# A change to a kernel

A Trainium2 kernel in raw Bass. Each change is traced through the code before it is run; then its result is given, and at the end why.

## The inputs

From the reference program:

~~~python
kernel_name = 'mk_xattn_ffn_d1_seqx_r4_fa3e8d'
~~~

The reference program's inputs, by name, type and shape:

~~~text
x: float32 [8, 256, 512]
fside_S2_0: float32 [256]
ctx_2048: float32 [8, 256, 512]
L0_xattn_k: float32 [32, 512]
L0_ffn_gate_w: float32 [8, 512]
L0_ffn_shared_wg: float32 [704, 512]
L0_ffn_shared_wu: float32 [704, 512]
L0_ffn_shared_wd: float32 [512, 704]
L0_ffn_exp_wg: float32 [8, 352, 512]
L0_ffn_exp_wu: float32 [8, 352, 512]
L0_ffn_exp_wd: float32 [8, 512, 352]
~~~

## The kernel

This version passes the check below. Parts that the changes do not touch are left out, as marked.

~~~python
from contextlib import ExitStack
import concourse.bass as bass
from concourse import mybir
ALU = mybir.AluOpType
ACT = mybir.ActivationFunctionType
AX_X = mybir.AxisListType.X
F32 = mybir.dt.float32
F16 = mybir.dt.float16
I32 = mybir.dt.int32
U32 = mybir.dt.uint32
P = 128
B, S, L = 8, 256, 512
NH = 8
H = S // NH
LB = L // P
HG = 8
G = H // HG
RG = HG * NH
TG = B * RG
Q = TG // P
T = B * S
COLS = B * NH * NH
E = 8
FF = 352
FK = -(-FF // P)
SFF = 704
SM = -(-SFF // P)
HALF = SFF % P
SH_GU = LB * 2 * SFF
SH_W = SH_GU + SM * L
SH_PIECE = 1024
SH_PIECES = -(-SH_W // SH_PIECE)
EX_W = 2 * LB * FF + FK * L
EX_PARTS = 4
EX_PIECE = EX_W // EX_PARTS
# ... lines 36 to 41 left out
WS = 256.0
SLOTS = -(-TILES // RING) * RING
CONST_W = 4 * P + 20 + SLOTS + Q + 1
KREV = L + P
def xattn_moe(nc, x, ctx, ctx_hidden, skip, krev, gate_w, shared_w, expert_w, consts, table0, zeros, out):
    scaled = nc.dram_tensor("scaled_filters", [H, KREV], F32).ap()
    filters = bass.AP(scaled.tensor, 0, [[KREV, H], [1, P], [1, L]])
# ... lines 49 to 51 left out
    pair_rows = nc.dram_tensor("pair_rows", [TROWS, L], F32).ap()
    table = nc.dram_tensor("pair_table", [TROWS, 2], I32).ap()
    with ExitStack() as stack:
        def sb(name, shape, dt):
            return stack.enter_context(nc.sbuf_tensor(name, shape, dt))
        def sem(name):
            return stack.enter_context(nc.semaphore(name))
        ps = stack.enter_context(nc.psum_tensor("banks", [P, 8, 512], F32))
        arena = sb("arena", [P, E * EX_W], F32)
        place = [0]
        def carve(words):
            place[0] += words
            return arena[:, place[0] - words:place[0]]
# ... lines 65 to 70 left out
        filt_raw = [carve(L) for _ in range(2)]
        fh = [carve(L // 2).bitcast(F16) for _ in range(2)]
        fl = [carve(L // 2).bitcast(F16) for _ in range(2)]
        ctx_tok = carve(Q * L).rearrange("p (q l) -> p q l", q=Q)
        x_tok2 = carve(Q * L).rearrange("p (q l) -> p q l", q=Q)
        filt_all = prod[0:H, 0:KREV]
        place[0] = E * EX_W - SH_W
        shared_gu = carve(SH_GU)
        shared_d = carve(SH_W - SH_GU)
        gu_h, gu_l = shared_gu[:, 0:SH_GU // 2].bitcast(F16), shared_gu[:, SH_GU // 2:SH_GU].bitcast(F16)
        d_n = SH_W - SH_GU
        d_h, d_l = shared_d[:, 0:d_n // 2].bitcast(F16), shared_d[:, d_n // 2:d_n].bitcast(F16)
        experts = arena[:, :].bitcast(F16)
        x_tok = [sb(f"x_tok{i}", [P, Q, L], F32) for i in range(2)] + [x_tok2]
        normed = sb("normed", [P, Q, L], F32)
        mixT = sb("mixT", [P, LB * TG], F32)
        xfh = sb("xfh", [P, LB, TG], F16)
        xfl = sb("xfl", [P, LB, TG], F16)
        silu = sb("silu", [P, 512], F32)
        hm = sb("hm", [P, 512], F32)
        skipped = hm
        hTh = sb("hTh", [P, SM, TG], F16)
        hTl = sb("hTl", [P, SM, TG], F16)
# ... lines 94 to 99 stand in the diff
        iota8 = con[:, 4 * P:4 * P + 8]
        minus_half = con[:, 4 * P + 8:4 * P + 12]
        first_row = con[:, 4 * P + 12:4 * P + 20]
        tile_no = con[0:1, 4 * P + 20:4 * P + 20 + SLOTS]
        part_no = con[:, CONST_W - 1:CONST_W]
        row_base = con[:, 4 * P + 20 + SLOTS:CONST_W - 1]
# ... lines 106 to 121 left out
        rank = sb("rank", [P, Q, E], F32)
# ... lines 123 to 134 left out
        past, past_n = (mixT[0:1, EX_PIECE + i * SLOTS * E:EX_PIECE + (i + 1) * SLOTS * E]
                        .rearrange("p (t e) -> p t e", e=E) for i in range(2))
        t_start = mixT[0:1, EX_PIECE + 2 * SLOTS * E:EX_PIECE + 2 * SLOTS * E + SLOTS]
# ... lines 138 to 150 left out
        small_in = sem("small_in")
        x_in = [sem(f"x_in{g}") for g in range(G)]
        ctx_in = [sem(f"ctx_in{g}") for g in range(G)]
        cT_in = [sem(f"cT_in{g}") for g in range(G)]
        filt_all_in = sem("filt_all_in")
        filt_scaled = sem("filt_scaled")
# ... lines 157 to 162 stand in the diff
        rows_sent = sem("rows_sent")
        pads_sent = sem("pads_sent")
        pairs_stored = sem("pairs_stored")
        ids_in = [sem(f"ids_in{i}") for i in range(RING)]
        rows_in = [sem(f"rows_in{i}") for i in range(RING)]
        added = sem("added")
# ... lines 169 to 175 left out
        mix_done = sem("mix_done")
# ... lines 177 to 198 left out
        gu_ready = sem("gu_ready")
        silu_ready = sem("silu_ready")
        hm_done = sem("hm_done")
        hh_ready = sem("hh_ready")
        hl_ready = sem("hl_ready")
        down_ready = sem("down_ready")
        base_ready = sem("base_ready")
        piece_h = sem("piece_h")
        shared_l = sem("shared_l")
        piece_l = sem("piece_l")
# ... lines 209 to 224 left out
        bank = [ps[:, i, :] for i in range(8)]
        GATE, UP = bank[4], bank[5]
        def turns_of(name, g):
# ... lines 228 to 232 left out
            elif name == "out":
                for q in range(Q):
                    yield x1_done, Q * g + q + 1
            elif name == "xf":
                for q in range(Q):
                    yield xfl_ready, Q * g + q + 1
                yield score_ready, g + 1
            elif name == "rank":
# ... lines 241 to 249 stand in the diff
            return bank[6 + (n + k) % 2]
        def backwards(v):
            return bass.AP(v.tensor, v.offset + L - 1, [v.ap[0], [-1, L]])
        def heads(v):
            return v.rearrange("p (a r) -> p a r", r=RG)
        def shared_width(i):
            return min(SH_PIECE, SH_W - i * SH_PIECE) if isinstance(i, int) else SH_PIECE
        def shared_piece(i, down, gate_up):
            down_pieces = d_n // SH_PIECE
            if isinstance(i, int) and i < down_pieces:
                return down[:, i * SH_PIECE:(i + 1) * SH_PIECE]
            return gate_up[:, bass.ds((i - down_pieces) * SH_PIECE, shared_width(i))]
# ... lines 262 to 268 stand in the diff
            def load_filter(s, par):
                sp.dma_start(filt_raw[par], filters[bass.ds(s, 1), :, :].rearrange("o p l -> (o p) l")
                             ).then_inc(filt_in[par], 16)
            def next_filter(s, par):
                sp.wait_ge(fl_ready, s - 1)
                load_filter(s, par)
            def load_rows(dst, src, done):
                for b2 in range(2):
                    sp.dma_start(dst[b2 * RG:(b2 + 1) * RG, :, :],
                                 src.rearrange("(q t) r l -> t r q l", t=2)[b2]).then_inc(done, 16)
# ... lines 279 to 283 left out
            def store(dst, src, done):
                for b2 in range(2):
                    sp.dma_start(dst.rearrange("(q t) r l -> t r q l", t=2)[b2],
                                 src[b2 * RG:(b2 + 1) * RG, :, :]).then_inc(done, 16)
            def load_shared(i, par):
                sp.dma_start(stage[par][:, 0:SH_PIECE], shared_w[:, bass.ds(i * SH_PIECE, SH_PIECE)]
                             ).then_inc(stage_in[par], 16)
            def next_shared(i, par):
# ... lines 292 to 302 stand in the diff
            sp.dma_start(filt_all, krev).then_inc(filt_all_in, 16)
            load_hidden(0)
            sp.dma_start(skip_col[:], skip).then_inc(small_in, 16)
            sp.dma_start(gate_raw[:], gate_w).then_inc(small_in, 16)
            load_rows(ctx_tok, ctx_rows[0], ctx_in[0])
# ... lines 308 to 319 left out
            for g in range(G):
                s0 = g * HG
# ... lines 322 to 326 left out
                elif g < G - 1:
# ... lines 328 to 331 left out
                    sp.wait_ge(mix_done, HG * g)
                    load_hidden(g + 1)
                if g > 0:
                    if g == 1:
                        sp.wait_ge(shared_l, SH_PIECES)
                    elif g == 2:
                        sp.wait_ge(rows_sent, 16 * 2 * Q)
# ... lines 339 to 346 left out
                with sp.Fori(0, 2 if g < G - 1 else 1) as j:
# ... lines 348 to 351 left out
                if 0 < g < G - 1:
                    sp.wait_ge(base_ready, Q * g)
                    store(out_rows[g - 1], x_tok[(g - 1) % 3], base_stored)
            sp.wait_ge(rows_sent, 16 * 2 * Q * 2)
            load_piece(0, 0)
# ... lines 357 to 366 stand in the diff
                load_expert(e)
            def load_tile(t, slot):
                r = sp.value_load(tile_row[0:1, bass.ds(t, 1)], min_val=0, max_val=TROWS - P)
                sp.dma_start(xg[slot], pair_rows[bass.ds(r, P), :]).then_inc(rows_in[slot], 16)
                sp.dma_start(ids[slot][:], table[bass.ds(r, P), :]).then_inc(ids_in[slot], 16)
            sp.wait_ge(tiles_ready, 1)
            sp.wait_ge(pads_sent, 16 * E)
            sp.wait_ge(rows_sent, 16 * 2 * Q * G)
# ... lines 375 to 377 left out
            load_expert(E - 1)
            sp.wait_ge(base_ready, Q * G)
            store(out_rows[G - 1], x_tok[(G - 1) % 3], base_stored)
            with sp.Fori(0, TILES // RING - 1) as j:
# ... lines 382 to 391 left out
        def _(pool):
            def outer(s, h, g, par):
                v = heads(vT[g % 2])[:, :, bass.ds(h * NH, NH)]
                c = heads(cT[g % 2])[:, :, bass.ds(h * NH, NH)]
                shape = [P, LB * B, NH, NH]
                nc.gpsimd.tensor_tensor(kv[par].rearrange("p (a i j) -> p a i j", i=NH, j=NH),
# ... lines 398 to 402 left out
            def place(q, k):
                return bass.IndirectOffsetOnAxis(ap=row[:, q, k:k + 1], axis=0)
            def send_rows(g):
                pool.wait_ge(pair_ready, g + 1)
                if g < G - 1:
                    pool.wait_ge(rows_kept, 16 * (g + 1))
                for q in range(Q):
                    for k in range(2):
                        nc.gpsimd.indirect_dma_start(out=pair_rows, out_offset=place(q, k), in_=kept[g][:, q, :],
                                                     in_offset=None).then_inc(rows_sent, 16)
            def send_pads():
                for e in range(E):
                    behind = bass.IndirectOffsetOnAxis(ap=pad_row[:, e:e + 1], axis=0)
# ... lines 416 to 422 left out
            def filter_low(s, par):
                pool.wait_ge(fh_ready, s + 1)
                nc.gpsimd.tensor_tensor(fl[par], backwards(filt_raw[par]), fh[par], ALU.subtract).then_inc(fl_ready, 1)
            def piece(i, par):
                width = shared_width(i)
                pool.wait_ge(piece_h, i + 1)
                nc.gpsimd.tensor_tensor(shared_piece(i, d_l, gu_l), stage[par][:, 0:width], shared_piece(i, d_h, gu_h),
                                        ALU.subtract).then_inc(shared_l, 1)
# ... lines 431 to 438 left out
            piece(0, 0)
            for g in range(G):
                s0 = g * HG
# ... lines 442 to 445 left out
                if g == 0:
                    piece(1, 1)
# ... lines 448 to 450 left out
                if g == 0:
                    piece(2, 0)
                elif g >= 2:
                    send_pairs()
                with pool.Fori(0, 2) as j:
                    for u in range(2):
                        pool.wait_ge(kvl_ready, s0 + 3 + 2 * j + u)
                        outer(s0 + 4 + 2 * j + u, 4 + 2 * j + u, g, u)
                        if g == 0:
                            piece(3 + 2 * j + u, (1 + u) % 2)
# ... lines 461 to 463 left out
                if g < G - 1:
                    pool.wait_ge(tokT_done, Q * (g + 2))
                    pool.wait_ge(cT_in[g + 1], 16)
                    for h in range(2):
                        pool.wait_ge(kvl_ready, s0 + HG + h - 1)
                        outer(s0 + HG + h, h, g + 1, h)
                        filter_low(s0 + HG + h, h)
                if g == 0:
# ... lines 472 to 480 stand in the diff
            send_pairs()
            def add_tile(t, slot):
                pool.wait_ge(r_y, t + 1)
                if not isinstance(t, int) or t > 0:
                    pool.wait_ge(added, 16 * t)
                pool.sem_inc(pool_passed, 1)
                pool.wait_ge(base_stored, 32 * G)
                nc.gpsimd.indirect_dma_start(
                    out=out, out_offset=bass.IndirectOffsetOnAxis(ap=ids[slot][:, 0:1], axis=0),
                    in_=yg[slot], in_offset=None, compute_op=ALU.add).then_inc(added, 16)
            add_tile(0, 0)
            with pool.Fori(0, (TILES - 3) // RING) as j:
# ... lines 493 to 497 left out
        def _(pe):
            turn = [0]
            def take():
                k = turn[0]
                turn[0] += 1
# ... lines 503 to 510 stand in the diff
                    last = nc.tensor.matmul(dst, wl, xh, start=False, stop=(k == n - 1))
                return last
            def convolve(s, par, first=False):
                pe.wait_ge(kvl_ready, s + 1)
                pe.wait_ge(fl_ready, s + 1)
                for n in range(LB):
                    if not first:
                        pe.wait_ge(prod_done, LB * s - LB + 1 + n)
                    last = split_products(
                        bank[n],
                        lambda m: (fh[par][:, (n - m) * P:(n - m + 1) * P], fl[par][:, (n - m) * P:(n - m + 1) * P]),
                        lambda m: (kvh[par][:, m * COLS:(m + 1) * COLS], kvl[par][:, m * COLS:(m + 1) * COLS]), n + 1)
                    last.then_inc(conv_ready, 1)
            def transpose_tile(dst, src, done):
                for lb in range(LB):
                    last = nc.tensor.transpose(dst[:, lb * P:(lb + 1) * P], src(lb), ident)
                last.then_inc(done, 1)
# ... lines 528 to 536 left out
            def mix_out(g):
                pe.wait_ge(mix_done, HG * (g + 1))
                for q in range(Q):
                    transpose_tile(take(), lambda lb: mixT[:, lb * TG + q * P:lb * TG + (q + 1) * P], outT_ready)
            def normed_out(g, q):
                t = take()
                pe.wait_ge(xf_ready, Q * g + q + 1)
                transpose_tile(t, lambda lb: normed[:, q, lb * P:(lb + 1) * P], xfT_ready)
            def logits(g):
# ... lines 546 to 548 left out
                for q in range(Q):
                    last = split_products(
# ... lines 551 to 553 left out
                last.then_inc(logit_ready, 1)
            def ranks(g):
                t = take()
                pe.wait_ge(picked_ready, g + 1)
                for q in range(Q + 1):
                    for k in range(q):
                        last = nc.tensor.matmul(t[:, q * E:(q + 1) * E], ones, picked[:, k, :],
                                                start=(k == 0), stop=(k == Q - 1))
                    if q < Q:
                        nc.tensor.matmul(t[:, q * E:(q + 1) * E], before, picked[:, q, :], start=(q == 0), stop=True)
                last.then_inc(rank_ready, 1)
            def gate_up(g, m, banks=(GATE, UP), ahead=0):
                pe.wait_ge(hm_done, SM * g + m + 1 - ahead)
                if g > 0:
                    pe.wait_ge(base_ready, Q * g)
                for half, dst in enumerate(banks[0:1] if half_tile(m) else banks):
                    def weights(lb):
                        c = bass.ds(lb * 2 * SFF + half * (SFF - HALF) + m * P, P)
                        return gu_h[:, c], gu_l[:, c]
# ... lines 573 to 587 stand in the diff
            skip_sum(0, 0)
            skip_sum(0, 1)
            for g in range(G):
                s0 = g * HG
                convolve(s0, 0, first=(g == 0))
                if g == 1:
                    for q in range(Q):
                        skip_sum(1, q)
                if g > 0:
                    mix_out(g - 1)
                convolve(s0 + 1, 1)
                if g == 1:
                    pe.wait_ge(shared_l, SH_PIECES)
                if g > 0:
                    normed_out(g - 1, 0)
                    normed_out(g - 1, 1)
# ... lines 604 to 607 left out
                if g > 0:
                    normed_out(g - 1, 2)
                    normed_out(g - 1, 3)
# ... lines 611 to 613 left out
                    prepare(1)
                convolve(s0 + 3, 1)
                if g > 0:
                    gate_up(g - 1, 1)
                with pe.Fori(0, 2) as j:
                    for u in range(2):
# ... lines 620 to 628 stand in the diff
                    skip_sum(g + 1, 0)
                    down(g - 1, 2)
                    skip_sum(g + 1, 1)
# ... lines 632 to 644 stand in the diff
            def need_of(t):
                return pe.value_load(tile_need[0:1, t:t + 1], min_val=EX_PARTS, max_val=E * EX_PARTS)
            pe.wait_ge(prod_done, LB * H)
            pairs_of_banks = ((GATE, UP), (bank[0], bank[1]))
            gate_up(G - 1, 0)
            ranks(G - 1)
            with pe.Fori(0, (SM - 2) // 2) as j:
                for u in range(2):
                    gate_up(G - 1, 1 + 2 * j + u, pairs_of_banks[(1 + u) % 2], 1)
            gate_up(G - 1, SM - 1, pairs_of_banks[(SM - 1) % 2], 1)
            def tile_in(t, slot, n):
                pe.wait_ge(rows_in[slot], 16 * n)
                transpose_tile(bank[2], lambda lb: xg[slot][:, lb * P:(lb + 1) * P], r_xT)
# ... lines 658 to 664 left out
            def tile_gate_up(t, par, w):
                pe.wait_ge(r_xl, t + 1)
                for half in range(2):
                    last = split_products(
                        bank[half][:, 0:FF],
                        lambda lb: (xgh[par][:, lb * P:(lb + 1) * P], xgl[par][:, lb * P:(lb + 1) * P]),
                        lambda lb: (experts[:, bass.ds(w + (half * LB + lb) * FF, FF)],
                                    experts[:, bass.ds(w + EX_W + (half * LB + lb) * FF, FF)]), LB)
                last.then_inc(r_gu, 1)
            def tile_hidden(t):
                pe.wait_ge(r_hm, t + 1)
                for k in range(FK):
                    c = min(k * P, FF - P)
                    last = nc.tensor.transpose(bank[3][:, k * P:(k + 1) * P], hm[:, c:c + P], ident)
                last.then_inc(r_hT, 1)
            def tile_down(t, w):
                pe.wait_ge(r_hl, t + 1)
                if not isinstance(t, int) or t > 0:
                    pe.wait_ge(r_y, t)
                last = split_products(
                    bank[4],
                    lambda k: (hgh[:, k * P:(k + 1) * P], hgl[:, k * P:(k + 1) * P]),
                    lambda k: (experts[:, bass.ds(w + 2 * LB * FF + k * L, L)],
                               experts[:, bass.ds(w + EX_W + 2 * LB * FF + k * L, L)]), FK)
                last.then_inc(r_down, 1)
            pe.wait_ge(piece_l, first_need)
# ... lines 691 to 693 left out
            for t in range(1, RING + 1):
                w, need = weights_of(t), need_of(t)
                pe.wait_ge(piece_l, need)
# ... lines 697 to 702 left out
            pe.wait_ge(piece_l, E * EX_PARTS)
            with pe.Fori(1, (TILES - 3) // RING) as j:
# ... lines 705 to 718 left out
        def _(act):
            def high_parts(s, par, n, reuse=True):
                act.wait_ge(filt_in[par], 16 * n)
                if reuse:
                    act.wait_ge(conv_ready, LB * s - LB)
                nc.scalar.activation(fh[par], backwards(filt_raw[par]), ACT.Copy).then_inc(fh_ready, 1)
                act.wait_ge(kv_ready, s + 1)
                nc.scalar.activation(kvh[par], kv[par], ACT.Copy).then_inc(kvh_ready, 1)
            def layer_norm(src, done):
                for q in range(Q):
                    nc.scalar.activation(normed[:, q, :], src[:, q, :], ACT.Identity, bias=shift[:, q:q + 1],
                                         scale=rstd[:, q:q + 1]).then_inc(done, 1)
# ... lines 731 to 738 left out
            def turned(g):
                if g >= 2:
                    act.wait_ge(mix_done, HG * (g - 1))
# ... lines 742 to 749 left out
            def normed_high(g, tiles=range(Q)):
                if g > 0:
                    act.wait_ge(gu_ready, SM * g)
                for q in tiles:
                    act.wait_ge(xfT_ready, Q * g + q + 1)
                    nc.scalar.copy(xfh[:, :, q * P:(q + 1) * P],
                                   turn_bank("xf", g, q).rearrange("p (a t) -> p a t", a=LB)).then_inc(xfh_ready, 1)
            def scores(g):
                act.wait_ge(logit_ready, g + 1)
                nc.scalar.activation(score[:], turn_bank("xf", g, Q)[:, 0:Q * E].rearrange("p (q e) -> p q e", e=E),
                                     ACT.Sigmoid, scale=1 / WS).then_inc(score_ready, 1)
            def gated(g, m, gate=GATE):
                act.wait_ge(gu_ready, SM * g + m + 1)
                p = slice(0, HALF if half_tile(m) else P)
                nc.scalar.activation(silu[p, :], gate[p, :], ACT.Silu, scale=1 / WS).then_inc(silu_ready, 1)
                act.wait_ge(hm_done, SM * g + m + 2)
# ... lines 766 to 784 stand in the diff
            nc.scalar.activation(gate_h[:], gate_raw[:], ACT.Copy, scale=WS).then_inc(gate_split_h, 1)
            values(0)
            turned(0)
            high_parts(0, 0, 1, reuse=False)
            for g in range(G):
                s0 = g * HG
                high_parts(s0 + 1, 1, s0 // 2 + 1, reuse=(g > 0))
                if g == 0:
                    shared(0, 0, 1)
                high_parts(s0 + 2, 0, s0 // 2 + 2)
                if g == 0:
                    shared(1, 1, 1)
# ... lines 797 to 800 left out
                if g == 0:
                    values(1)
                    turned(1)
                    shared(2, 0, 2)
                else:
                    normed_high(g - 1, range(2, Q))
                    scores(g - 1)
                    gated(g - 1, 0)
                with act.Fori(0, 2) as j:
                    for u in range(2):
                        if g == 0:
                            shared(3 + 2 * j + u, (1 + u) % 2, j + 2 + u)
                        high_parts(s0 + 4 + 2 * j + u, u, s0 // 2 + 3 + j)
                        if g > 0:
                            gated(g - 1, 1 + 2 * j + u)
                if g > 0:
                    gated(g - 1, SM - 1)
                if g < G - 1:
                    if g > 0:
                        values(g + 1)
                        turned(g + 1)
                    high_parts(s0 + HG, 0, s0 // 2 + HG // 2 + 1)
                if g == 0:
# ... lines 824 to 842 stand in the diff
            act.wait_ge(base_stored, 32 * (G - 1))
            for e in range(E - 3, E):
                if e == E - 2:
                    tile_high(0, 0)
                elif e == E - 1:
                    act.wait_ge(down_ready, Q * G)
                expert(e)
            def tile_silu(t):
                act.wait_ge(r_gu, t + 1)
                nc.scalar.activation(silu[:, 0:FF], bank[0][:, 0:FF], ACT.Silu, scale=1 / WS).then_inc(r_silu, 1)
            def tile_out(t, slot, n):
                act.wait_ge(ids_in[slot], 16 * n)
                act.wait_ge(r_down, t + 1)
                if not isinstance(t, int) or t >= RING:
                    act.wait_ge(added, 16 * (t - RING + 1))
                nc.scalar.activation(yg[slot], bank[4], ACT.Copy, scale=ids[slot][:, 1:2].bitcast(F32)
                                     ).then_inc(r_y, 1)
            def tile_hidden_high(t):
                act.wait_ge(r_hT, t + 1)
                nc.scalar.copy(hgh, bank[3][:, 0:FK * P]).then_inc(r_hh, 1)
# ... lines 863 to 872 left out
            with act.Fori(1, (TILES - 3) // RING) as j:
# ... lines 874 to 887 left out
        def _(dve):
# ... lines 889 to 894 left out
            def low_parts(s, par):
                dve.wait_ge(kvh_ready, s + 1)
                nc.vector.tensor_tensor(kvl[par], kv[par], kvh[par], ALU.subtract).then_inc(kvl_ready, 1)
            def finish(s, h, g):
                products(s, h, g)
                total(s, h)
            def products(s, h, g):
                if not isinstance(s, int) or s > 0:
                    dve.wait_ge(mix_done, s)
                for n in range(LB):
                    dve.wait_ge(conv_ready, LB * s + n + 1)
                    c = heads(cT[g % 2])[:, n * B:(n + 1) * B, bass.ds(h * NH, NH)]
                    nc.vector.tensor_tensor(
                        prod[:, n * COLS:(n + 1) * COLS].rearrange("p (b i j) -> p b i j", i=NH, j=NH),
                        bank[n].rearrange("p (b i j) -> p b i j", i=NH, j=NH),
                        c[:, :, :, None].to_broadcast([P, B, NH, NH]), ALU.mult).then_inc(prod_done, 1)
            def total(s, h):
                dve.wait_ge(prod_done, LB * s + LB)
                nc.vector.tensor_reduce(heads(mixT)[:, :, bass.ds(h * NH, NH)],
                                        prod.rearrange("p (a i j) -> p a j i", i=NH, j=NH), AX_X, ALU.add
                                        ).then_inc(mix_done, 1)
# ... lines 916 to 919 left out
            def shift_by(done):
                nc.vector.scalar_tensor_tensor(out=shift[:], in0=meanvar[:, :, 0], scalar=-1.0, in1=rstd[:],
                                               op0=ALU.mult, op1=ALU.mult).then_inc(done, 1)
# ... lines 923 to 943 left out
            def normed_low(g, tiles=range(Q)):
                for q in tiles:
                    dve.wait_ge(xfh_ready, Q * g + q + 1)
                    c = slice(q * P, (q + 1) * P)
                    nc.vector.tensor_tensor(xfl[:, :, c], turn_bank("xf", g, q).rearrange("p (a t) -> p a t", a=LB),
                                            xfh[:, :, c], ALU.subtract).then_inc(xfl_ready, 1)
# ... lines 950 to 962 left out
            def pairs(g):
                t = turn_bank("rank", g, 0)
                if g > 0:
                    dve.wait_ge(pairs_stored, 16 * 2 * Q * g)
                    dve.wait_ge(rows_sent, 16 * 2 * Q * g)
                dve.wait_ge(rank_ready, g + 1)
                link(nc.vector.tensor_tensor(rank[:], t[:, 0:Q * E].rearrange("p (q e) -> p q e", e=E),
                                             next_row[:, None, :].to_broadcast([P, Q, E]), ALU.add))
                nc.vector.tensor_tensor(next_row[:], next_row[:], t[:, Q * E:(Q + 1) * E], ALU.add
                                        ).then_inc(rank_used, 1)
                for k in range(2):
                    i = nc.vector.tensor_tensor(rankhot[:, :, k, :], onehot[:, :, k, :], rank[:], ALU.mult)
                    link(i)
                link(nc.vector.tensor_reduce(rowf[:], rankhot[:], AX_X, ALU.add))
                link(nc.vector.tensor_copy(row[:], rowf[:]),
                     nc.vector.tensor_scalar(pad_row[:], next_row[:], part_no, None, ALU.add),
                     nc.vector.tensor_scalar(tok_ids[:], row_base, float(RG * g), None, ALU.add),
                     nc.vector.tensor_tensor(wsum[:], top[:, :, 0], top[:, :, 1], ALU.add))
                link(nc.vector.tensor_scalar(wsum[:], wsum[:], 1e-20, None, ALU.add))
                link(nc.vector.reciprocal(winv[:], wsum[:]))
                link(nc.vector.tensor_tensor(wtop[:], top[:, :, 0:2], winv[:, :, None].to_broadcast([P, Q, 2]), ALU.mult))
                link(nc.vector.tensor_scalar(pair[:, :, :, 1].bitcast(F32), wtop[:], ROUTE_SCALE / WS, None, ALU.mult),
                     nc.vector.tensor_copy(pair[:, :, 0, 0], tok_ids[:]))
                nc.vector.tensor_copy(pair[:, :, 1, 0], tok_ids[:]).then_inc(pair_ready, 1)
            def tile_table():
# ... lines 988 to 1001 left out
                link(nc.vector.tensor_tensor(t_row[:], t_row[:], t_start, ALU.subtract),
                     nc.vector.tensor_scalar(tile_w[:], t_exp[:], float(E - 1), float(2 * EX_W), ALU.min, ALU.mult))
                link(nc.vector.tensor_scalar(t_exp[:], t_exp[:], float(E - 1), None, ALU.min))
                link(nc.vector.tensor_scalar(tile_need[:], t_exp[:], float(EX_PARTS), float(EX_PARTS), ALU.mult, ALU.add))
                nc.vector.tensor_scalar(tile_row[:], t_row[:], float(E * EROWS // P), float(P), ALU.min, ALU.mult
                                        ).then_inc(tiles_ready, 1)
            def gated(g, m, up=UP):
                dve.wait_ge(silu_ready, SM * g + m + 1)
                if not isinstance(m, int) or SM * g + m > 0:
                    dve.wait_ge(hl_ready, SM * g + m)
                p = slice(0, HALF if half_tile(m) else P)
                if half_tile(m):
                    up = GATE[HALF:2 * HALF, :]
                nc.vector.scalar_tensor_tensor(out=hm[p, :], in0=up, scalar=1 / WS, in1=silu[p, :], op0=ALU.mult,
                                               op1=ALU.mult).then_inc(hm_done, 1)
                dve.wait_ge(hh_ready, SM * g + m + 1)
                one = "p o t -> p (o t)"
                nc.vector.tensor_tensor(hTl[p, bass.ds(m, 1), :].rearrange(one), hm[p, :],
                                        hTh[p, bass.ds(m, 1), :].rearrange(one), ALU.subtract).then_inc(hl_ready, 1)
            def add_shared(g, q):
                dve.wait_ge(down_ready, Q * g + q + 1)
                r = x_tok[g % 3][:, q, :]
                nc.vector.scalar_tensor_tensor(out=r, in0=bank[4 + q % 2], scalar=1 / WS, in1=r, op0=ALU.mult,
                                               op1=ALU.add).then_inc(base_ready, 1)
            def mixed(g):
                for q in range(Q):
                    dve.wait_ge(outT_ready, Q * g + q + 1)
                    r = x_tok[g % 3][:, q, :]
                    nc.vector.scalar_tensor_tensor(out=r, in0=turn_bank("out", g, q), scalar=1 / WS, in1=r,
# ... lines 1031 to 1048 stand in the diff
            dve.wait_ge(const_in, 16)
            nc.vector.tensor_copy(next_row[:], first_row).then_inc(hm_done, 1)
            dve.wait_ge(gate_split_h, 1)
            nc.vector.scalar_tensor_tensor(out=gate_l[:], in0=gate_raw[:], scalar=WS, in1=gate_h[:], op0=ALU.mult,
                                           op1=ALU.subtract).then_inc(gate_split_l, 1)
            skip_product(0, 0)
# ... lines 1055 to 1058 left out
            for g in range(G):
                s0 = g * HG
                low_parts(s0 + 1, 1)
                products(s0, 0, g)
                if g == 0:
                    total(s0, 0)
                else:
                    if g == 1:
# ... lines 1067 to 1072 stand in the diff
                    normed_low(g - 1, range(0, 2))
                total(s0 + 1, 1)
                if g == 0:
                    skip_term(0, 2)
                    skip_term(0, 3)
                    values(1)
                else:
                    low_parts(s0 + 3, 1)
                    normed_low(g - 1, range(2, Q))
# ... lines 1082 to 1084 left out
                if g > 0:
                    pick(g - 1)
                    gated(g - 1, 0)
                with dve.Fori(0, 2) as j:
                    for u in range(2):
# ... lines 1090 to 1092 left out
                        if g > 0:
                            gated(g - 1, 1 + 2 * j + u)
                if g == 0:
                    low_parts(s0 + HG, 0)
                finish(s0 + HG - 1, HG - 1, g)
                if g == 0:
                    skip_product(1, 0)
                    skip_term(1, 0)
# ... lines 1101 to 1108 stand in the diff
                    add_shared(g - 1, 0)
                    add_shared(g - 1, 1)
                    skip_product(g + 1, 0)
                    skip_term(g + 1, 0)
                    add_shared(g - 1, 2)
                    skip_term(g + 1, 1)
                    skip_term(g + 1, 2)
# ... lines 1116 to 1139 stand in the diff
                    tile_table()
            def tile_low(t, par):
                dve.wait_ge(r_xh, t + 1)
                nc.vector.tensor_tensor(xgl[par], bank[2], xgh[par], ALU.subtract).then_inc(r_xl, 1)
            for e in range(E - 3, E):
                if e == E - 2:
                    tile_low(0, 0)
                expert(e)
# ... lines 1148 to 1150 left out
            def tile_gated(t):
                dve.wait_ge(r_silu, t + 1)
                nc.vector.scalar_tensor_tensor(out=hm[:, 0:FF], in0=bank[1][:, 0:FF], scalar=1 / WS,
                                               in1=silu[:, 0:FF], op0=ALU.mult, op1=ALU.mult).then_inc(r_hm, 1)
            def tile_hidden_low(t):
                dve.wait_ge(r_hh, t + 1)
                nc.vector.tensor_tensor(hgl, bank[3][:, 0:FK * P], hgh, ALU.subtract).then_inc(r_hl, 1)
# ... lines 1158 to 1160 left out
            with dve.Fori(0, (TILES - 3) // 2) as j:
# ... lines 1162 to 1171 left out
def constants():
# ... lines 1173 to 1188 left out
    return con, table, np.zeros((P, L), np.float32)
def kernel(x, fside_S2_0, ctx_2048, L0_xattn_k, L0_ffn_gate_w, L0_ffn_shared_wg, L0_ffn_shared_wu, L0_ffn_shared_wd,
# ... lines 1191 to 1194 left out
    def rows(w, n):
# ... lines 1196 to 1209 left out
    last = np.concatenate([np.zeros((E, L, FK * P - FF), ed.dtype), ed[:, :, whole:]], -1)
    ed = np.concatenate([ed[:, :, 0:whole], last], -1)
    t = lambda w: np.swapaxes(w, -1, -2)
    arrays = {
# ... lines 1214 to 1217 left out
        "gate_w": rows(a["gate"].T, LB),
        "shared_w": padded(np.concatenate([rows(sd, SM), rows(gu, LB)], -1), SH_PIECES * SH_PIECE),
        "expert_w": np.concatenate([rows(t(a["eg"]), LB), rows(t(a["eu"]), LB), rows(t(ed), FK)], -1),
# ... lines 1221 to 1225 left out
    out = nc.dram_tensor("out", (T + P, L), F32, kind="ExternalOutput").ap()
    xattn_moe(nc, *args, out)
    r = run_bass_kernel_spmd(nc, [arrays], core_ids=[0])
    return r.results[0]["out"][0:T].reshape(B, S, L)
~~~

## The check

Each version is built for the chip and then run in the instruction-level simulator with its race detector on. The run must end, and the outputs must be finite and agree with the reference within bounds. A version can fail by a data race, a semaphore race, a deadlock, NaN or inf, wrong values, a read of memory that it has not written, or a refusal by the build. The simulator fills memory that was never written with NaN and refuses most reads of bytes that still belong to an earlier tile.

## Change 1, to the kernel above

~~~diff
--- before.py
+++ after.py
@@ -94,6 +94,11 @@
         stages = sb("stages", [P, 2 * EX_PIECE], F32)
         stage = [stages[:, 0:EX_PIECE], stages[:, EX_PIECE:2 * EX_PIECE],
                  x_tok[1].rearrange("p q l -> p (q l)")[:, 0:EX_PIECE], mixT[:, 0:EX_PIECE]]
+        early = [e * EX_W + EX_W for e in range(3)]
+        def raw_piece(e, c):
+            if isinstance(e, int) and 1 <= e <= 2:
+                return arena[:, early[e] + c * EX_PIECE:early[e] + (c + 1) * EX_PIECE]
+            return stage[c]
         kept = [stages[:, 0:Q * L].rearrange("p (q l) -> p q l", q=Q)] * 2 + [ctx_tok, normed]
         con = sb("con", [P, CONST_W], F32)
         ident, block8, before, ones = (con[:, i * P:(i + 1) * P] for i in range(4))
@@ -157,6 +162,7 @@
         filt_stored = sem("filt_stored")
         filt_in = [sem(f"filt_in{i}") for i in range(2)]
         stage_in = [sem(f"stage_in{i}") for i in range(RING)]
+        early_in = [[sem(f"early_in{e}{c}") for c in range(EX_PARTS)] for e in range(1, 3)]
         init_done = sem("init_done")
         base_stored = sem("base_stored")
         rows_kept = sem("rows_kept")
@@ -241,9 +247,10 @@
                 yield rank_used, g + 1
         turn_order = [("prep", 0)]
         for g in range(G):
-            turn_order += [("out", g - 1), ("xf", g - 1), ("rank", g - 1)] if g > 0 else []
+            turn_order += [("out", g - 1), ("xf", g - 1)] if g > 0 else []
+            turn_order += [("rank", g - 1)] if 0 < g < G - 1 else []
             turn_order += [("prep", g + 1)] if g < G - 1 else []
-        turn_order += [("out", G - 1), ("xf", G - 1), ("rank", G - 1)]
+        turn_order += [("out", G - 1), ("rank", G - 2), ("xf", G - 1), ("rank", G - 1)]
         turn_read = [t for name, g in turn_order for t in turns_of(name, g)]
         def turn_bank(name, g, k):
             n = sum(len(list(turns_of(*w))) for w in turn_order[:turn_order.index((name, g))])
@@ -262,7 +269,8 @@
         def half_tile(m):
             return isinstance(m, int) and m == 0
         def pieces_after(m):
-            return {1: [(3, 0), (3, 1)], 2: [(3, 2), (3, 3)], 3: [(4, 0), (4, 1)], SM - 1: [(4, 2), (4, 3)]}.get(m, [])
+            first = EX_PARTS * 2 + 3 * (m - 1)
+            return [divmod(i, EX_PARTS) for i in range(first, min(first + 3, EX_PARTS * 5)) if m > 0]
         block = stack.enter_context(nc.Block())
         @block.sync
         def _(sp):
@@ -292,11 +300,13 @@
                 sp.wait_ge(shared_l, i - 1)
                 load_shared(i, par)
             def load_piece(e, c):
-                sp.dma_start(stage[c], expert_w[bass.ds(e, 1), :, c * EX_PIECE:(c + 1) * EX_PIECE]
-                             .rearrange("e p n -> (e p) n")).then_inc(stage_in[c], 16)
+                done = early_in[e - 1][c] if isinstance(e, int) and 1 <= e <= 2 else stage_in[c]
+                sp.dma_start(raw_piece(e, c), expert_w[bass.ds(e, 1), :, c * EX_PIECE:(c + 1) * EX_PIECE]
+                             .rearrange("e p n -> (e p) n")).then_inc(done, 16)
             def load_expert(e):
+                before = 0 if isinstance(e, int) and e == 3 else e - 1
                 for c in range(EX_PARTS):
-                    sp.wait_ge(piece_l, (e - 1) * EX_PARTS + c + 1)
+                    sp.wait_ge(piece_l, before * EX_PARTS + c + 1)
                     load_piece(e, c)
             load_rows(x_tok[0], x_rows[0], x_in[0])
             sp.dma_start(con[:], consts).then_inc(const_in, 16)
@@ -357,10 +367,14 @@
             load_piece(0, 1)
             sp.wait_ge(base_stored, 32 * 2)
             load_piece(0, 2)
+            sp.wait_ge(mix_done, H)
+            for c in range(EX_PARTS):
+                load_piece(1, c)
             sp.wait_ge(outT_ready, Q * G)
             load_piece(0, 3)
-            with sp.Fori(1, 4) as e:
-                load_expert(e)
+            for c in range(EX_PARTS):
+                load_piece(2, c)
+            load_expert(3)
             sp.wait_ge(base_ready, Q * (G - 1))
             store(out_rows[G - 2], x_tok[(G - 2) % 3], base_stored)
             with sp.Fori(4, E - 1) as e:
@@ -472,9 +486,10 @@
                     piece(7, 1)
                     piece(8, 0)
                     pool.wait_ge(init_done, 48)
-                else:
+                elif g < G - 1:
                     send_rows(g - 1)
             inverse_root(2 * G - 1)
+            send_rows(G - 2)
             send_pairs()
             send_rows(G - 1)
             send_pads()
@@ -503,8 +518,8 @@
                 if k >= 2:
                     pe.wait_ge(*turn_read[k - 2])
                 return bank[6 + k % 2]
-            def split_products(dst, w, x, n):
-                for k in range(n):
+            def split_products(dst, w, x, n, first=0, end=None):
+                for k in range(first, end or n):
                     (wh, wl), (xh, xl) = w(k), x(k)
                     nc.tensor.matmul(dst, wh, xh, start=(k == 0), stop=False)
                     nc.tensor.matmul(dst, wh, xl, start=False, stop=False)
@@ -573,15 +588,20 @@
                     last = split_products(dst, weights, lambda lb: (xfh[:, lb, :], xfl[:, lb, :]), LB)
                 last.then_inc(gu_ready, 1)
             def down(g, q):
-                if q == 0:
-                    pe.wait_ge(hl_ready, SM * (g + 1))
                 if q >= 2:
                     pe.wait_ge(base_ready, Q * g + q - 1)
                 rows = [slice(0, HALF if half_tile(k) else P) for k in range(SM)]
-                last = split_products(
-                    bank[4 + q % 2],
-                    lambda k: (hTh[rows[k], k, q * P:(q + 1) * P], hTl[rows[k], k, q * P:(q + 1) * P]),
-                    lambda k: (d_h[rows[k], k * L:(k + 1) * L], d_l[rows[k], k * L:(k + 1) * L]), SM)
+                terms = (bank[4 + q % 2],
+                         lambda k: (hTh[rows[k], k, q * P:(q + 1) * P], hTl[rows[k], k, q * P:(q + 1) * P]),
+                         lambda k: (d_h[rows[k], k * L:(k + 1) * L], d_l[rows[k], k * L:(k + 1) * L]), SM)
+                if q == 0:
+                    pe.wait_ge(hm_done, SM * (g + 1) + (1 if g < G - 1 else 0))
+                    pe.wait_ge(hl_ready, SM * (g + 1) - 1)
+                    split_products(*terms, end=SM - 1)
+                    pe.wait_ge(hl_ready, SM * (g + 1))
+                    last = split_products(*terms, first=SM - 1)
+                else:
+                    last = split_products(*terms)
                 last.then_inc(down_ready, 1)
             pe.wait_ge(const_in, 16)
             prepare(0)
@@ -620,9 +640,8 @@
                         convolve(s0 + 4 + 2 * j + u, u)
                         if g > 0:
                             gate_up(g - 1, 2 + 2 * j + u)
-                if g > 0:
+                if 0 < g < G - 1:
                     ranks(g - 1)
-                if 0 < g < G - 1:
                     down(g - 1, 0)
                     down(g - 1, 1)
                     prepare(g + 1)
@@ -632,13 +651,16 @@
                     skip_sum(g + 1, 2)
                     down(g - 1, 3)
                     skip_sum(g + 1, 3)
+            mix_out(G - 1)
             down(G - 2, 0)
             down(G - 2, 1)
-            mix_out(G - 1)
+            ranks(G - 2)
             down(G - 2, 2)
+            normed_out(G - 1, 0)
+            normed_out(G - 1, 1)
             down(G - 2, 3)
-            for q in range(Q):
-                normed_out(G - 1, q)
+            normed_out(G - 1, 2)
+            normed_out(G - 1, 3)
             logits(G - 1)
             def weights_of(t):
                 return pe.value_load(tile_w[0:1, bass.ds(t, 1)], min_val=0, max_val=(E - 1) * 2 * EX_W)
@@ -766,19 +788,24 @@
                 if g > 0:
                     act.wait_ge(down_ready, Q * g)
                 nc.scalar.copy(hTh[p, bass.ds(m, 1), :].rearrange("p o t -> p (o t)"), hm[p, :]).then_inc(hh_ready, 1)
-            def piece(dst, par, n, width, scaled_too=False):
+            def expert(e, *parts):
+                for c in parts or range(EX_PARTS):
+                    high = experts[:, e * (2 * EX_W) + c * EX_PIECE:e * (2 * EX_W) + (c + 1) * EX_PIECE]
+                    if 2 <= e <= 3 and c == 0:
+                        act.wait_ge(piece_l, EX_PARTS * e)
+                    if e == 4 and c == 0:
+                        act.wait_ge(rows_sent, 16 * 2 * Q * (G - 1))
+                    if 1 <= e <= 2:
+                        act.wait_ge(early_in[e - 1][c], 16)
+                    else:
+                        shared = len(range(c, SH_PIECES, 2)) if c < 2 else 0
+                        act.wait_ge(stage_in[c], 16 * (shared + max(e - 1, 1)))
+                    nc.scalar.activation(high, raw_piece(e, c), ACT.Copy, scale=WS).then_inc(piece_h, 1)
+            def shared(i, par, n):
                 act.wait_ge(stage_in[par], 16 * n)
-                raw = stage[par][:, 0:width]
-                high = nc.scalar.activation(dst, raw, ACT.Copy, scale=WS)
-                if scaled_too:
-                    high = nc.scalar.activation(raw, raw, ACT.Copy, scale=WS)
-                high.then_inc(piece_h, 1)
-            def expert(e, parts=range(EX_PARTS)):
-                for c in parts:
-                    shared = len(range(c, SH_PIECES, 2)) if c < 2 else 0
-                    piece(experts[:, bass.ds(e * (2 * EX_W) + c * EX_PIECE, EX_PIECE)], c, shared + e + 1, EX_PIECE)
-            def shared(i, par, n):
-                piece(shared_piece(i, d_h, gu_h), par, n, shared_width(i), True)
+                raw = stage[par][:, 0:shared_width(i)]
+                nc.scalar.activation(shared_piece(i, d_h, gu_h), raw, ACT.Copy, scale=WS)
+                nc.scalar.activation(raw, raw, ACT.Copy, scale=WS).then_inc(piece_h, 1)
             act.wait_ge(filt_all_in, 16)
             nc.scalar.activation(filt_all, filt_all, ACT.Copy, scale=WS).then_inc(filt_scaled, 1)
             act.wait_ge(small_in, 32)
@@ -824,19 +851,18 @@
                     shared(7, 1, 4)
                     shared(8, 0, 5)
             act.wait_ge(mix_done, H)
-            expert(0)
+            expert(0, 0, 1, 2)
             feed_norm(G - 1)
             normed_high(G - 1)
-            expert(1)
+            expert(0, 3)
+            expert(1, 0, 1)
             scores(G - 1)
+            expert(1, 2, 3)
             gates = (GATE, bank[0])
-            expert(2)
-            gated(G - 1, 0)
-            act.wait_ge(rows_sent, 16 * 2 * Q * (G - 1))
-            for m in range(1, SM):
+            for m in range(SM):
                 gated(G - 1, m, gates[m % 2])
                 for e, c in pieces_after(m):
-                    expert(e, [c])
+                    expert(e, c)
             def tile_high(t, par):
                 act.wait_ge(r_xT, t + 1)
                 nc.scalar.copy(xgh[par], bank[2]).then_inc(r_xh, 1)
@@ -1031,18 +1057,17 @@
                                                    op0=ALU.mult, op1=ALU.add).then_inc(x1_done, 1)
                 dve.wait_ge(x1_done, Q * (g + 1))
                 moments(x_tok[g % 3])
-                if g < G - 1:
-                    total(HG * (g + 1), 0)
+            def mixed_shift(g):
                 dve.wait_ge(rstd_ready, (2 * g + 2 if g < G - 1 else 2 * G - 1) + 1)
                 shift_by(shift_ready)
             def expert_piece(e, c):
                 at = e * (2 * EX_W) + c * EX_PIECE
                 dve.wait_ge(piece_h, SH_PIECES + e * EX_PARTS + c + 1)
                 nc.vector.scalar_tensor_tensor(
-                    out=experts[:, bass.ds(at + EX_W, EX_PIECE)], in0=stage[c], scalar=WS,
+                    out=experts[:, bass.ds(at + EX_W, EX_PIECE)], in0=raw_piece(e, c), scalar=WS,
                     in1=experts[:, bass.ds(at, EX_PIECE)], op0=ALU.mult, op1=ALU.subtract).then_inc(piece_l, 1)
-            def expert(e, parts=range(EX_PARTS)):
-                for c in parts:
+            def expert(e, *parts):
+                for c in parts or range(EX_PARTS):
                     expert_piece(e, c)
             value_moments(0)
             values(0)
@@ -1067,6 +1092,8 @@
                         skip_term(1, 2)
                         skip_term(1, 3)
                     mixed(g - 1)
+                    total(s0, 0)
+                    mixed_shift(g - 1)
                 low_parts(s0 + 2, 0)
                 products(s0 + 1, 1, g)
                 if g > 0:
@@ -1101,8 +1128,8 @@
                     skip_term(1, 1)
                 else:
                     gated(g - 1, SM - 1)
-                    pairs(g - 1)
                     if g < G - 1:
+                        pairs(g - 1)
                         value_moments(g + 1)
                         values(g + 1)
                 if 0 < g < G - 1:
@@ -1116,24 +1143,26 @@
                     low_parts(s0 + HG, 0)
                     add_shared(g - 1, 3)
                     skip_term(g + 1, 3)
-            for c in range(EX_PARTS - 1):
-                expert_piece(0, c)
+            mixed(G - 1)
             add_shared(G - 2, 0)
+            mixed_shift(G - 1)
             add_shared(G - 2, 1)
-            mixed(G - 1)
+            pairs(G - 2)
+            expert(0, 0, 1)
             add_shared(G - 2, 2)
+            expert(0, 2)
+            normed_low(G - 1, range(0, 2))
             add_shared(G - 2, 3)
-            normed_low(G - 1)
-            expert_piece(0, EX_PARTS - 1)
-            expert_piece(1, 0)
+            normed_low(G - 1, range(2, Q))
+            expert(0, 3)
+            expert(1, 0, 1)
             pick(G - 1)
-            expert(1, range(1, EX_PARTS))
-            expert(2)
+            expert(1, 2, 3)
             ups = (UP, bank[1])
-            gated(G - 1, 0)
-            pairs(G - 1)
-            for m in range(1, SM):
+            for m in range(SM):
                 gated(G - 1, m, ups[m % 2])
+                if m == 0:
+                    pairs(G - 1)
                 for e, c in pieces_after(m):
                     expert_piece(e, c)
                 if m == 3:
~~~

### Trace

1. The diff, hunk by hunk.
   - `raw_piece` and `early`: raw experts 1 and 2 are staged in `arena` at words 2·EX_W and 3·EX_W.
   - `early_in`: eight new semaphores.
   - `turn_order`: rank G-2 moves behind out G-1, affecting banks 6 and 7.
   - `pieces_after`: three pieces per m.
   - SP: `load_piece` and `load_expert`, early loads, `Fori(1, 4)` gone.
   - Pool: `send_rows(G - 2)` follows the last `inverse_root`.
   - PE: `split_products` takes a range, `down(g, 0)` splits its wait, and the tail is reordered.
   - ACT: `expert` and `shared` rewritten, new waits on `piece_l`, `rows_sent` wait moved.
   - DVE: `mixed_shift` split off, `pairs(G - 2)` moved, tail reordered.

2. Sizes: LB=4, Q=4, G=4, H=32, TG=512, SM=6, HALF=64. SH_W=5632+3072=8704, so SH_PIECES=9. EX_W=4352 and EX_PIECE=1088. Expert e owns words 4352e to 4352(e+1), high half first. `early[1]`=8704 (expert 2's place) and `early[2]`=13056 (expert 3's place). Each 4·1088=4352 words fit exactly.

3. Are the old tenants of 8704..17408 dead when the DMAs land? The carves before `filt_raw` are left out. The visible shapes of two each of vT, cT, kv, kvh, kvl plus prod would give 18432. That puts `ctx_tok` at 20480 and `x_tok2` at 22528. Raw 1 waits `mix_done` 32. Every `total` follows `prod_done`, which follows `conv_ready`, which follows reads of kv, kvh, kvl and filters. Raw 2 is issued later still. `ctx_tok` holds kept rows 2 but lies in expert 4's place (17408..21760) and expert 5's, so neither raw block reaches it on this layout.

4. Does expert 2's high half overwrite raw 1 before DVE reads it? ACT waits `piece_l` 8 at (2,0), which is the low of (1,3). DVE's low (2,c) waits for that ACT piece. For (3,0) the wait is 12, the low of (2,3). Closed.

5. Can those waits cycle? `pieces_after` gives m=1: (2,0),(2,1),(2,2); m=2: (2,3),(3,0),(3,1); m=3: (3,2),(3,3),(4,0); m=4: (4,1),(4,2),(4,3); m=0 and m=5: none. At m=2 ACT issues (2,3) before waiting 12; DVE finishes `gated` m=2 and does (2,3), meeting it. Before the loop DVE does `expert(1, 2, 3)`, meeting 8. `expert(e, c)` with c=0 passes the tuple (0,), which is truthy, so only one part runs.

6. Stage counts. Stage 0 gets five shared loads, then experts 0, 3, 4. ACT waits 16·(5+1), 16·(5+2), 16·(5+3) by `max(e - 1, 1)`. Stage 1 has four shared; stages 2 and 3 none. `load_expert(3)` uses `before`=0 and waits `piece_l` c+1, so expert 0's part c is consumed. Expert 4 waits 12+c+1. Each load follows the consumer of the previous one, so increments cannot mix. The early semaphores each see one DMA, and the full 16 means all data landed, as the Trainium skill's DMA page states. The dynamic e in `Fori(4, E - 1)` fails the `isinstance` test and takes `stage_in`, as ACT expects.

7. Turn order. PE takes: mix_out(2), normed and logits 2, then mix_out(3), ranks(2), normed_out(3, 0..3), logits(3), ranks(3). The list reads out 2, xf 2, out 3, rank 2, xf 3, rank 3. They match (the start of `logits` is left out; `xf` counts five). `ranks(2)` waits x1_done 15; normed_out(3,0) waits x1_done 16; (3,1) waits rank_used 3; (3,2) waits xfl_ready 13.

8. Does the tail deadlock?
   - `mix_out(3)` alternates with `mixed(3)`.
   - `down(2,0)` needs hm_done 19 and hl_ready 18, both from the g=3 pass, so `add_shared(2,0)` runs.
   - `mixed_shift(3)` waits rstd_ready 8 from Pool's `inverse_root(7)`, fed by `moments` before it. Pool no longer stands at send_rows(2) first, which would need pairs(2).
   - `pairs(2)` needs rank_ready 3; PE reaches `ranks(2)` after down(2,1), without needing DVE beyond x1_done 15.
   - down(2,2) needs base_ready 9 and down(2,3) needs 10, both earlier on DVE. normed_out(3,1) needs pairs(2), which precedes `expert(0, 0, 1)`.
   - ACT does expert 0 parts 0..2 before feed_norm(3): these need rows_sent 256 and base_stored 64, from groups 0 and 1. Part 3 needs outT_ready 16, already met by then.
   - ACT does (0,3),(1,0),(1,1) before `scores`; DVE's same pieces precede `pick`. No cycle.

9. Pool protocol. pairs(2) waits rows_sent 256 and pairs_stored 256: rows 0,1 go at g=1,2 and pairs 0,1 at g=2,3. pairs(3) waits 384 of each, from send_rows(2) and the following send_pairs. Can rows 3 satisfy ACT's 384 before rows 2 land? send_rows(3) needs pair_ready 4, which follows DVE's own wait for 384. Closed. ACT's 384 stands before (4,0), the first write that can touch `ctx_tok`; it needs only pair_ready 3, long past.

10. The split `down`. For g<3, hm_done 6(g+1)+1 means all six gated products plus the initial increment: the ACT read of bank 4 (through silu_ready) and the DVE read of bank 5 are finished. For g=3 the value 24 means m=0..4 are done; m=5 uses banks 0 and 1, so banks 4 and 5 are free. hl_ready 23 covers k=0..4, then 24 covers k=5. `start=(k == 0)` holds only in the first call and `stop` only at k=5. The accumulation page of the Trainium skill asks for one opening matmul per group; nothing else enters bank 4 between.

11. State kept across the delayed pairs(2): `onehot`, `top` and `picked` must survive until it runs. pick(3) follows pairs(2) on DVE, and pairs(2) waits rank_ready 3, so the PE read of `picked` is over. `total(s0, 0)` has only moved out of `mixed`. `shift` and `meanvar` see no writer between `moments` and `mixed_shift`; add_shared touches x_tok[2], not x_tok[0]. `feed_norm`'s body is left out, so its guard on `normed` is not visible; it is not changed.

12. `shared` keeps two copies with the increment on the second, as before. ACT is strict FIFO per the Trainium skill. All new operands are SBUF. Later writes over `x_tok2` and the shared weights keep base_stored 96 and the tail's waits.

13. No fault found. The riskiest access is expert 2's high half over raw expert 1, closed by `act.wait_ge(piece_l, EX_PARTS * e)`. The residual risk is the unseen carve list and `feed_norm`. The forecast is a pass.

Verdict before the run: it passes the check (chance of passing: 86 in 100).

### Result

The version passed the check.

## Why change 1 passed

A near version failed with a data race:

~~~text
PsumBankConflict: PSUM bank conflict (core 0): PE WRITE(banks) and the earlier Activation READ(banks) both use PSUM bank 4, partitions 0-31, and nothing orders them: the earlier instruction is Activation instruction #88 and engine PE is only synchronized with Activation instructions through #87.
Prior Instruction I-6786 : ACT Activation wait:S[gu_ready]>=6 out=[dt.float32@silu_set:[[512, 128], [1, 512]]] in=[dt.float32@banks_set+2048:[[4096, 128], [1, 512]], 0, 0.00390625, 0] func=ActivationFunctionType.Silu  update:S[silu_ready]++1
[cut]
~~~

From that version to this one:

~~~diff
--- before.py
+++ after.py
@@ -596,4 +596,5 @@
                          lambda k: (d_h[rows[k], k * L:(k + 1) * L], d_l[rows[k], k * L:(k + 1) * L]), SM)
                 if q == 0:
+                    pe.wait_ge(hm_done, SM * (g + 1) + (1 if g < G - 1 else 0))
                     pe.wait_ge(hl_ready, SM * (g + 1) - 1)
                     split_products(*terms, end=SM - 1)
~~~

The place most easily broken is the earlier start of `down(g, 0)`. It writes bank 4, which is also `GATE`, the input of ACT's Silu in `gated`. The old `down` waited `hl_ready, SM * (g + 1)`. That count includes the last low part, which follows its product, which follows its Silu, so bank 4 was free.

The split version starts five of the six terms at `hl_ready, SM * (g + 1) - 1`, which covers only m=0..4. In the near version nothing else guarded the bank for g=0. Its message shows a PE write to bank 4 against a Silu that waits `gu_ready` >= 6. That is g=0, m=5, the one Silu that the count 5 leaves out. PE was synchronized through ACT #87, and the Silu is #88.

The added wait requires `hm_done` 7 for g=0: one initial increment plus six products. Each product waits `silu_ready`, so the sixth proves that Silu finished, and its own read of `UP`, bank 5, too. For g=3 the count 24 covers m=0..4, and m=5 uses banks 0 and 1.

The deciding rule, that two engines' accesses to one bank and quadrant must be ordered, is in the message and on the Trainium skill's PSUM page.

On a chip. No chip run of this version is shown, and a pass in the simulator leaves that open.

The trace in hindsight. The forecast was right. Step 10 decided it: it names the ACT read of bank 4 and the DVE read of bank 5, and closes both by the `hm_done` count. Step 13 ranked another access as riskiest, the write over raw expert 1; no run shown tests that one alone.

Step 9 is false in "it needs only pair_ready 3". `send_rows(2)` also waits `rows_kept` 48, since 2 < G - 1, and stands behind `inverse_root(2 * G - 1)`. The same step calls (4,0) the first write that can touch `ctx_tok`; on step 3's layout (4,0) writes words 17408..17952 and 19584..20128, and the first to reach 20480 is DVE's low half of (4,1), which still follows ACT's wait.

Step 3 rests on left-out carve lines, and step 11 leaves the body of `feed_norm` open. The pass settles both doubts for the simulator only.

To carry over. When a wait is lowered so that an accumulation can start before its last input is ready, check what else the old count protected, above all the last read of the PSUM bank that the accumulation overwrites.
